# A change to a kernel

A Trainium2 kernel in raw Bass. Each change is traced through the code before it is run; then its result is given, and at the end why.

## The inputs

From the reference program:

~~~python
kernel_name = 'mk_gnn_resnorm_d4_gnn_r8_b8fc40'
~~~

The reference program's inputs, by name, type and shape:

~~~text
x: float32 [12500, 64]
src: int32 [200000]
dst: int32 [200000]
edge_attr_32: float32 [200000, 32]
edge_attr_64: float32 [200000, 64]
edge_attr_64_n2: float32 [200000, 64]
edge_attr_64_n3: float32 [200000, 64]
L0_gnn_Wq: float32 [64, 64]
L0_gnn_bq: float32 [64]
L0_gnn_Wk: float32 [64, 64]
L0_gnn_bk: float32 [64]
L0_gnn_Wv: float32 [64, 64]
L0_gnn_bv: float32 [64]
L0_gnn_Ws: float32 [64, 64]
L0_gnn_bs: float32 [64]
L0_gnn_Wg: float32 [192, 1]
L0_gnn_bg: float32 [1]
L0_gnn_ln_g: float32 [64]
L0_gnn_ln_b: float32 [64]
L0_gnn_prelu_a: float32 []
L1_gnn_W: float32 [64, 128]
L1_gnn_attn_l: float32 [2, 64]
L1_gnn_attn_r: float32 [2, 64]
L1_gnn_bn_gamma: float32 [64]
L1_gnn_bn_beta: float32 [64]
L2_gnn_W_msg: float32 [128, 64]
L2_gnn_W_q: float32 [128, 64]
L2_gnn_W_k: float32 [128, 64]
L2_gnn_W_out: float32 [64, 64]
L2_gnn_gamma: float32 [64]
L2_gnn_beta: float32 [64]
L3_gnn_msg_w1: float32 [2, 96, 64]
L3_gnn_msg_b1: float32 [2, 64]
L3_gnn_msg_w2: float32 [2, 64, 64]
L3_gnn_msg_b2: float32 [2, 64]
L3_gnn_upd_w1: float32 [128, 64]
L3_gnn_upd_b1: float32 [64]
L3_gnn_upd_w2: float32 [64, 64]
L3_gnn_upd_b2: float32 [64]
~~~

## The kernel

This version passes the check below. Parts that the changes do not touch are left out, as marked.

~~~python
from contextlib import ExitStack
import numpy as np
import concourse.bass as bass
from concourse import mybir
F32 = mybir.dt.float32
I32 = mybir.dt.int32
U32 = mybir.dt.uint32
U8 = mybir.dt.uint8
ALU = mybir.AluOpType
ACT = mybir.ActivationFunctionType
AX = mybir.AxisListType
P = 128
J = 28
G = 7
QUAD = 4
ENDS, LATE = (4, 3), 3
FD = 64
SYNC_HELPS = (0, 1, 2, 3)
# ... lines 19 to 24 stand in the diff
SKIPPED = 1.0e9
BC = ["L0_gnn_Wg", "L0_gnn_ln_g", "L0_gnn_ln_b", "L2_gnn_gamma", "L2_gnn_beta", "L3_gnn_msg_b1",
      "L3_gnn_msg_b2", "L3_gnn_upd_b2"]
def at(i, per, k):
    return i * per + k
def hold(e, sem, value, passed):
    e.wait_ge(sem, value)
    e.sem_inc(passed, 1)
def rows_of(i, b, size):
    return bass.ds(i * (2 * size) + b * size, size)
# ... lines 35 to 39 left out
class Program:
    def __init__(self, nc, ins, out, n_nodes, real_pp, ctx):
# ... lines 42 to 45 left out
        self.nodes_pp = ins["x"].shape[0] // P
        self.n_edges = P * self.edges_pp
        self.n_rows = P * self.nodes_pp
        self.chunks = self.edges_pp // J
        self.last = J - self.spare
        assert 0 < self.last <= J
        self.groups = self.nodes_pp // G
        assert self.chunks % 2 == 0 and self.groups % 2 == 0 and J % QUAD == 0
        self.find_rows, self.find_cols = ins["dst_table"].shape
        self.gather_width = (2 * FD, FD, FD, P)
        def dram(name, shape, dt=F32):
            return nc.dram_tensor(name, shape, dt).ap()
        n, e = self.n_rows, self.n_edges
        self.qv_table = dram("qv_table", [n, 2 * FD])
        self.k_table = dram("k_table", [n, FD])
        self.k_edges = dram("k_edges", [e, FD])
        self.row_at = dram("row_at", [self.chunks // 2, 2 * 2 * P], U32)
# ... lines 63 to 68 stand in the diff
        self.width = [h * (d + 2) if h else d for h, d in self.shape]
        self.sums = [dram(f"sums{k}", [e, w]) for k, w in enumerate(self.width)]
        def keep(name, shape, dt=F32):
            return ctx.enter_context(nc.sbuf_tensor(name, shape, dt))
        self.x = keep("x_now", [P, self.nodes_pp, FD])
        self.aux = keep("aux_now", [P, self.nodes_pp, FD])
        self.same = keep("same", [P, self.edges_pp])
        self.pen = keep("pen", [P, self.edges_pp])
        self.node = keep("node_number", [P, self.nodes_pp])
# ... lines 78 to 83 stand in the diff
        self.x_share = keep("x_share", [P, self.nodes_pp])
        self.mean_share = keep("mean_share", [P, self.nodes_pp])
        self.bias_share = keep("bias_share", [P, self.nodes_pp])
        self.skip_gate = keep("skip_gate", [P, self.nodes_pp])
        self.msg_bias = keep("msg_bias", [P, FD])
        self.eps = keep("eps", [P, 2])
        self.ident = keep("ident", [P, P])
# ... lines 91 to 94 left out
        self.first = keep("first_dst", [P, 1])
        self.first_index = keep("first_index", [P, 1], U32)
        self.fix_from = keep("fix_from", [P, 1], U32)
        self.fix_to = keep("fix_to", [P, 1], U32)
# ... lines 99 to 137 left out
def setup_phase(p, sems):
    nc, ins = p.nc, p.ins
    Q, T = p.find_rows // P, p.nodes_pp
    with ExitStack() as ctx:
        sb = lambda n, s, d=F32: ctx.enter_context(nc.sbuf_tensor(n, s, d))
        sem = lambda n: sems.enter_context(nc.semaphore(n))
# ... lines 144 to 157 left out
        zeroed, cut, added = sem("zeroed"), sem("cut"), sem("rows_added")
# ... lines 159 to 161 left out
        def _(e):
            with nc.allow_non_contiguous_dma(reason="one element of every table row"):
# ... lines 164 to 247 left out
def search_phase(p, sems):
    nc, ins = p.nc, p.ins
    W, T, groups = p.find_cols, p.nodes_pp, p.groups
# ... lines 251 to 254 left out
    with ExitStack() as ctx:
        sb = lambda n, s, d=F32: ctx.enter_context(nc.sbuf_tensor(n, s, d))
        sem = lambda n: sems.enter_context(nc.semaphore(n))
# ... lines 258 to 266 left out
        ends = sb("ends", [P, T])
# ... lines 268 to 286 left out
        s_end, s_endst, s_last, s_shifted = sem("s_end"), sem("s_endst"), sem("s_last"), sem("s_shifted")
        s_index, s_fix = sem("s_index"), sem("s_fix")
        s_xps, s_xt = sem("s_xps"), sem("s_xt")
        s_proj, s_taken = sem("s_proj"), sem("s_taken")
        s_outst = [sem(f"s_outst{u}") for u in range(outs)]
        stored = lambda u: 32 * len(batches[u::outs])
        aside = sb("aside_numbers", [p.chunks // 2, 2 * P], U32)
# ... lines 294 to 299 stand in the diff
        @block.sync
        def _(e):
            def late(to, of):
                e.dma_start(to, of).then_inc(p.late, 16)
                p.lates += 16
            load = lambda e, to, of: load_weight(p, e, to, of)
            for c in range(8, 24):
# ... lines 307 to 314 left out
            with nc.allow_non_contiguous_dma(reason="four short columns"):
# ... lines 316 to 328 left out
            with nc.allow_non_contiguous_dma(reason="short columns"):
                for n in range(2):
                    s = slice(n * FD, (n + 1) * FD)
# ... lines 332 to 338 left out
                    late(p.bn_affine[s, 1:2], column("L1_gnn_bn_beta"))
            for k in range(2):
                e.dma_start(p.er_edges.rearrange("(p j) f -> p (j f)", p=P)[:, k * p.edges_pp:(k + 1) * p.edges_pp],
                            p.zeros[:, 0:p.edges_pp]).then_inc(er_cleared, 16)
            e.wait_ge(s_end, 1)
            e.dma_start(p.end_table.rearrange("(p t) a -> p (t a)", p=P), ends[:, :]).then_inc(s_endst, 16)
            e.wait_ge(s_at, 1)
# ... lines 346 to 352 stand in the diff
                if t % G == 0:
                    after(e, s_counted, t // G - ring + 1)
                e.indirect_dma_start(picked[:, t % (ring * G), :], None, ins["dst_table"],
                                     bass.IndirectOffsetOnAxis(ap=p.row_u[:, t:t + 1], axis=0))\
                    .then_inc(s_got[t // G], 16)
            for u in range(outs):
                e.wait_ge(s_outst[u], stored(u))
            e.wait_ge(p.loaded, p.loads)
            for n in range(p.begun):
                e.indirect_dma_start(p.qv_tiles[n // J][:, n % J, :], None, p.qv_table,
                                     bass.IndirectOffsetOnAxis(ap=p.first_src[:, n:n + 1], axis=0))\
                    .then_inc(p.qv_gathered[n // J][n % J // QUAD], 16)
            e.indirect_dma_start(firsts[:, :], None, p.k_table,
                                 bass.IndirectOffsetOnAxis(ap=p.first_index[:, 0:1], axis=0)).then_inc(p.k_first, 16)
            for t in [*range(1, T), 0]:
# ... lines 368 to 370 left out
                if t == half:
                    e.wait_ge(s_endst, 16)
                    e.indirect_dma_start(fix_f[:, :], None, p.end_table,
                                         bass.IndirectOffsetOnAxis(ap=p.first_index[:, 0:1], axis=0))\
# ... lines 375 to 378 left out
                e.indirect_dma_start(p.k_edges, bass.IndirectOffsetOnAxis(ap=p.start_ix[:, t:t + 1], axis=0),
                                     k_all[:, t, :], None, bounds_check=p.n_edges - 1,
                                     oob_is_err=False).then_inc(p.k_sent, 16)
        @block.vector
        def _(e):
# ... lines 384 to 395 left out
            def ends_of(g):
                now = slice(g * G, (g + 1) * G)
                e.wait_ge(s_got[g], 16 * G)
                of = slice(g % ring * G, (g % ring + 1) * G)
# ... lines 400 to 403 left out
            def take(u):
                b, o, n = u // 2, u // 2 % outs, len(units[u])
                of = slice(2 * (u % 2), 2 * (u % 2) + n)
                to = slice(4 * (u % 2), 4 * (u % 2) + 2 * n)
                rows = slice(4 * u, 4 * u + 2 * n)
# ... lines 409 to 422 left out
            def indices(now):
                e.tensor_tensor(end_of_any[:, now], ends[:, now], starts[:, now], ALU.is_gt)
# ... lines 425 to 439 left out
            e.scalar_tensor_tensor(ends[:, 0:half], p.row[:, 0:half], float(W), count[:, 0:half], ALU.mult, ALU.add)
            e.drain()
            e.tensor_copy(starts[:, 1:half], ends[:, 0:half - 1])
            e.drain()
            indices(slice(1, half))
            for g in range(half // G, groups):
                taken_and_ends(g)
            e.scalar_tensor_tensor(ends[:, half:], p.row[:, half:], float(W), count[:, half:], ALU.mult, ALU.add)
            e.drain().then_inc(s_end, 1)
            e.sem_inc(s_last, 1)
            e.tensor_copy(starts[:, half:], ends[:, half - 1:T - 1])
# ... lines 451 to 454 left out
            indices(slice(half, T))
            indices(slice(0, 1))
# ... lines 457 to 466 left out
            e.tensor_tensor(p.degree[:, :], ends[:, :], starts[:, :], ALU.subtract)
            e.tensor_tensor(held_before[:, :], p.held_by[:, :], held_before[:, :], ALU.subtract)
            e.drain()
            e.scalar_tensor_tensor(p.degree[:, :], held_before[:, :], -float(p.spare), p.degree[:, :],
                                   ALU.mult, ALU.add)
            e.drain()
            e.tensor_tensor(p.degree[:, :], p.degree[:, :], p.real[:, :], ALU.mult)
            e.tensor_scalar(count[:, :], ends[:, :], -1.0, 0.0, ALU.add, ALU.max)
            e.drain()
# ... lines 476 to 482 stand in the diff
            e.reciprocal(p.mean_share[:, :], p.mean_share[:, :])
            e.drain()
            e.tensor_tensor(p.bias_share[:, :], p.mean_share[:, :], p.degree[:, :], ALU.mult)
            e.drain()
            e.tensor_tensor(p.mean_share[:, :], p.mean_share[:, :], p.live[:, :], ALU.mult)
            e.wait_ge(p.loaded, p.loads)
# ... lines 489 to 536 left out
        def _(e):
            e.wait_ge(p.x_in, 16 * 9)
            e.wait_ge(s_quartered, 1)
            def turn(b):
                after(e, s_xt, b - 1)
                for i in batches[b]:
                    two = p.x[:, 2 * i:2 * i + 2, :].rearrange("p n f -> p (n f)")
                    last = e.transpose(xt_ps[:, b % 2, i % QUAD, :], two, p.ident[:, :])
# ... lines 545 to 560 left out
            e.matmul(ps_b[:, 3, 0:1], shift[:, :], ends[:, T - 1:T], start=True, stop=True)
# ... lines 562 to 578 left out
        def _(e):
# ... lines 580 to 584 left out
            def store(b):
                o, rows = b % outs, slice(8 * b, 8 * b + 2 * len(batches[b]))
# ... lines 587 to 594 left out
class EdgePhase:
    def __init__(self, p, layer, ctx, gather_from, gather_into, parts=1, gathered=None, merged=False):
        nc = p.nc
        self.p, self.k = p, layer
        self.heads, self.depth = p.shape[layer]
        self.width = p.width[layer]
        self.rounds = p.chunks // 2
        self.gather_from, self.gather_into = gather_from, gather_into
        tag = f"edge{layer}"
        self.sb = lambda n, s, d=F32: ctx.enter_context(nc.sbuf_tensor(f"{tag}_{n}", s, d))
        self.ps = lambda n, s: ctx.enter_context(nc.psum_tensor(f"{tag}_{n}", s, F32))
        self.sem = lambda n: ctx.enter_context(nc.semaphore(f"{tag}_{n}"))
# ... lines 607 to 609 left out
        self.sums = [self.sb(f"sums{b}", [P, J, self.width]) for b in (0, 1)]
        self.index = [self.sb(f"ix{b}", [P, J], U32) for b in (0, 1)]
# ... lines 612 to 614 left out
        self.begun = gathered is not None
        self.gathered = gathered if self.begun else \
            [[self.sem(f"gathered{b}_{c}") for c in range(parts)] for b in (0, 1)]
# ... lines 618 to 625 left out
        self.cut, self.end = 0, J
        self.passed = self.sem("passed")
        self.opening = self.alone + 1
        self.sync_helps = layer in SYNC_HELPS
        self.scalar_step = 1 if layer in SCALAR_HELPS else 2 if layer in SCALAR_HELPS_SECOND else 0
        self.taken_off = 16 * (self.sync_helps + (self.scalar_step > 0))
        wide = p.gather_width[layer]
# ... lines 633 to 635 left out
        assert p.gather_width[layer] in (FD, P) and gather_from.shape[1] == wide
        if self.sync_helps:
            self.sync_rows = self.sb("sync_rows", [P, wide])
            self.sync_in, self.placed, self.last_in = self.sem("sync_in"), self.sem("placed"), self.sem("last_in")
            self.at_sync, self.at_sync_in = self.sb("at_sync", [1, P], U32), self.sem("at_sync_in")
        if self.scalar_step:
            self.scalar_rows_now = self.sb("scalar_rows", [P, wide])
            self.scalar_in, self.laid, self.other_in = self.sem("scalar_in"), self.sem("laid"), self.sem("other_in")
            self.at_scalar, self.at_scalar_in = self.sb("at_scalar", [1, P], U32), self.sem("at_scalar_in")
# ... lines 645 to 664 left out
    def in_bank(self, n):
        at_ = self.taken_of_bank
        self.taken_of_bank += n
        assert self.taken_of_bank <= 512
        return self.bank[:, at_:at_ + n]
    def sync(self, e, attrs, size=J):
        p = self.p
        out = p.sums[self.k].rearrange("(p j) f -> p j f", p=P)
        def load_index(b, now):
            e.dma_start(self.index[b][:, :], p.ins["src"][:, now]).then_inc(self.index_in[b], 16)
        def load(b, n):
            for tiles, of in attrs:
                e.dma_start(tiles[b], of[:, bass.ds(n * size, size), :]).then_inc(self.attr_in[b], 16)
        def store(b, now):
            e.dma_start(out[:, now, :], self.sums[b][:, :, :]).then_inc(self.stored[b], 16)
# ... lines 680 to 682 left out
        def turn(i, helped=False, helps_next=False, others=None):
            if helped:
                self.place(e, i, helps_next)
            for b in (0, 1):
# ... lines 687 to 692 left out
                load_index(b, bass.ds(i * (2 * J) + (2 + b) * J, J))
                hold(e, self.attr_free[b], at(i, 1, 1), self.passed)
                load(b, i * 2 + (2 + b))
                if helps_next:
# ... lines 697 to 700 left out
                    self.fetch(e, slice(b * P // 2, (b + 1) * P // 2), self.at_sync, self.sync_rows, self.sync_in)
                hold(e, self.ready[b], at(i, 1, 1), self.passed)
                store(b, rows_of(i, b, J))
        if self.sync_helps:
# ... lines 705 to 707 left out
            if self.scalar_step == 2:
                pairs = (self.rounds - 1 - self.opening) // 2
                assert self.opening + 2 * pairs == self.rounds - 1
# ... lines 711 to 724 left out
        for b in (0, 1):
# ... lines 726 to 731 left out
            e.dma_start(out[:, first + cut:first + J, :], self.sums[b][:, cut:J, :]).then_inc(self.stored[b], 16)
# ... lines 733 to 737 left out
        first = self.opening + self.scalar_step - 1
        return self.scalar_step > 0 and i in range(first, self.rounds - 1, self.scalar_step)
    def fetch(self, e, rows, numbers, to, landed):
        for first in range(rows.start, rows.stop, BATCH):
            now = slice(first, min(first + BATCH, rows.stop))
            _, starts = self.p.nc.values_load_multi_w_load_instructions(
                numbers[:, now],
                engines=[e.engine], min_val=0, max_val=self.row_bytes * (self.p.n_rows - 1),
                skip_runtime_bounds_check_because="src holds node numbers below n_nodes")
            for r, start in zip(range(now.start, now.stop), starts):
                e.dma_start(to[r:r + 1, :].bitcast(U8), self.flat_from[:, bass.ds(start, self.row_bytes)])\
                    .then_inc(landed, 16)
    def load_numbers(self, e, i, which, to, landed):
        now = slice(self.first_at + which * P, self.first_at + (which + 1) * P)
        e.dma_start(to[:, :], self.p.row_at[bass.ds(i, 1), now]).then_inc(landed, 16)
# ... lines 753 to 771 left out
    def fetch_rows(self, e, rows, ready=None):
# ... lines 773 to 778 left out
    def scalar_rounds(self, e, both):
# ... lines 780 to 787 left out
        first = self.opening - 1
        if self.scalar_step == 1:
            both(first, tell=16 * (first + 1),
                 rows=(slice(0, half), slice(half, whole)), ready=(first, 0, False))
            with e.Fori(first + 1, self.rounds - 2) as i:
                both(i, lay=(i, i - first, True),
                     rows=(slice(0, half), slice(half, whole)), ready=(i, i - first, True))
# ... lines 795 to 797 left out
        def two(i, k, tells, lays):
            both(i, lay=(i, k, True) if lays else None, tell=None if lays else 16 * (first + 1),
                 rows=(slice(0, quarter), slice(quarter, half)), ready=(i, k, lays))
            both(i + 1, tell=tells, rows=(slice(half, half + quarter), slice(half + quarter, whole)))
        pairs = (self.rounds - 2 - first) // 2
        assert first + 2 * pairs == self.rounds - 2
        two(first, 0, 16 * (first + 2), False)
        with e.Fori(1, pairs) as k:
            two(k * 2 + first, k, at(k, 16, 16 * (first + 2)), True)
        both(self.rounds - 2, lay=(self.rounds - 2, pairs, False))
    def store_cut(self, e):
        first, out = (2 * self.rounds - 1) * J, self.p.sums[self.k].rearrange("(p j) f -> p j f", p=P)
        e.wait_ge(self.cut_laid, 1)
        e.dma_start(out[:, first:first + self.cut, :], self.sums[1][:, 0:self.cut, :]).then_inc(self.stored[1], 16)
    def all_stored(self, b):
        return 16 * (self.rounds + (1 if b and self.cut else 0)) + 1
    def gpsimd(self, e):
# ... lines 815 to 817 left out
        for i in range(self.rounds):
            for b in (0, 1):
                n = 2 * i + b
                u = self.buffer(i, b)[0]
                now = self.index[b][:, :] if n >= len(self.gathered) else self.p.first_src[:, n * J:(n + 1) * J]
                if n >= len(self.gathered):
# ... lines 824 to 829 left out
                for j in range(last):
# ... lines 831 to 835 left out
                    landed = self.last_in if last_alone else self.other_in if other_alone else \
                        self.gathered[u][j * self.parts // J]
                    e.indirect_dma_start(self.gather_into(u, j), None, self.gather_from,
                                         bass.IndirectOffsetOnAxis(ap=now[:, j:j + 1], axis=0))\
# ... lines 840 to 846 left out
    def wait_part(self, e, i, b, c, placed=True):
        u, (times, per, more) = self.buffer(i, b)
        columns = 16 * J // self.parts
        if isinstance(i, int) and (i, b) == (self.rounds - 1, 1):
            spare = min(max((c + 1) * J // self.parts - self.p.last, 0), J // self.parts)
            if spare < J // self.parts:
                e.wait_ge(self.gathered[u][c], (times * per + more) * columns - 16 * spare)
            return
        off = self.taken_off
        if c < self.parts - 1 or not off:
            e.wait_ge(self.gathered[u][c], at(times, per * columns, more * columns))
            return
        if not self.begun:
            e.wait_ge(self.gathered[u][c], at(i, columns - off * b, columns - off * b))
        elif isinstance(i, int) and i < 2:
            e.wait_ge(self.gathered[u][c], (columns, columns - off, columns, 2 * columns - off)[2 * i + b])
        else:
            more = columns if b else -off
            if placed:
                e.wait_ge(self.gathered[u][c], at(i, columns - off * b, more))
            else:
                hold(e, self.gathered[u][c - 1], at(i, columns, columns * b), self.passed)
                hold(e, self.gathered[u][c], at(i, columns - off * b, more), self.passed)
# ... lines 870 to 903 left out
    def running_softmax(self, e, i, b, first=0, end=J):
        h, peak, score, now = self.heads, self.peak[b], self.score, slice(first, end)
        pen = self.p.pen[:, rows_of(i, b, J)] if (first, end) == (0, J) else \
            self.p.pen[:, (2 * i + b) * J + first:(2 * i + b) * J + end]
# ... lines 908 to 911 left out
        for n in range(0 if self.merged else h):
            e.tensor_tensor_scan(out=peak[:, n, 1 + first:1 + end], data0=pen, data1=score[:, n, now],
                                 initial=peak[:, n, first:first + 1], op0=ALU.add, op1=ALU.max)
        e.drain()
        e.tensor_tensor(self.weight_arg[:, :, now], score[:, :, now], peak[:, :, 1 + first:1 + end], ALU.subtract)
# ... lines 917 to 919 left out
        e.tensor_tensor(self.decay_arg[:, :, now], self.lag[:, :, now], peak[:, :, 1 + first:1 + end],
                        ALU.subtract).then_inc(self.to_exp, 1)
    def exponentials(self, e, i, b, decay, more=None):
        now = slice(0, J) if more is None else self.columns(more)
        weights = self.weights(b) if more is None else self.by_head(self.part(more))[:, :, self.depth, :]
        e.wait_ge(self.to_exp, at(i, 2, 1 + b + (more or 0)))
        rows = decay.shape[2]
# ... lines 927 to 935 left out
    def columns(self, more):
        return slice(self.cut, self.end) if more else slice(0, self.cut)
    def part(self, more):
        wide = 1 + (self.end - self.cut if more else self.cut)
# ... lines 940 to 955 left out
        now = self.part(more)[:, first:first + n, :].rearrange("p f j -> p (f j)")
# ... lines 957 to 959 left out
        now = self.val[b][:, first:first + n, :].rearrange("p f j -> p (f j)")
        return e.tensor_tensor_scan(out=now, data0=keep[:, 0:n, :].rearrange("p f j -> p (f j)"), data1=now,
                                    initial=0.0, op0=ALU.mult, op1=ALU.add)
    def lay_out(self, e, i, b):
# ... lines 964 to 966 left out
        if h:
            e.activation(self.sums[b][:, :, n:n + h], self.peak[b][:, :, 1:].rearrange("p h j -> p j h"), ACT.Copy)
        e.activation(self.sums[b][:, :, 0:n], self.val[b][:, :, 1:].rearrange("p f j -> p j f"), ACT.Copy)\
            .then_inc(self.ready[b], 1)
        e.drain().then_inc(self.val_free[b], 1)
    def lay_out_cut(self, e, how):
        n, h, cut = self.summed_rows, self.heads, slice(0, self.cut)
        e.wait_ge(self.stored[1], 16 * (self.rounds - 1) + 1)
        if h:
            how(self.sums[1][:, cut, n:n + h], self.peak[1][:, :, 1:1 + self.cut].rearrange("p h j -> p j h"))
        how(self.sums[1][:, cut, 0:n], self.part(0)[:, :, 1:].rearrange("p f j -> p j f"))\
            .then_inc(self.cut_laid, 1)
    def lay_out_first(self, e):
        i, n, h, cut = self.rounds - 1, self.summed_rows, self.heads, self.cut
        e.wait_ge(self.part_summed, 1 if cut else 2 * self.rounds)
        e.wait_ge(self.stored[1], 16 * i + 1)
        if h:
            e.activation(self.sums[1][:, cut:self.end, n:n + h],
                         self.peak[1][:, :, 1 + cut:1 + self.end].rearrange("p h j -> p j h"), ACT.Copy)
        e.activation(self.sums[1][:, cut:self.end, 0:self.split],
                     self.last_sums()[:, 0:self.split, 1:].rearrange("p f j -> p j f"), ACT.Copy)\
            .then_inc(self.ready[1], 1)
    def lay_out_rest(self, e):
        n, cut = self.summed_rows, self.cut
        e.wait_ge(self.stored[1], 16 * (self.rounds - 1) + 1)
        e.tensor_copy(self.sums[1][:, cut:self.end, self.split:n],
# ... lines 993 to 996 left out
class Chained:
    def __init__(self, ph, peaks_ps, turned_ps, sums_ps):
        self.ph, self.h, self.d, self.n = ph, ph.heads, ph.depth, ph.summed_rows
# ... lines 1000 to 1015 left out
    def gpsimd(self, e, drained=False):
        ph = self.ph
        if drained:
            e.drain()
        table = ph.p.sums[ph.k]
        for b in (0, 1):
            e.wait_ge(ph.stored[b], ph.all_stored(b))
        e.indirect_dma_start(self.row[:, :], None, table,
                             bass.IndirectOffsetOnAxis(ap=ph.p.fix_from[:, 0:1], axis=0)).then_inc(self.got, 16)
        e.wait_ge(self.fixed, 1)
        e.indirect_dma_start(table, bass.IndirectOffsetOnAxis(ap=ph.p.fix_to[:, 0:1], axis=0),
                             self.row[:, :], None, bounds_check=ph.p.n_edges - 1, oob_is_err=False)\
# ... lines 1028 to 1030 left out
        ph, p, h, n = self.ph, self.ph.p, self.h, self.n
# ... lines 1032 to 1069 left out
    def tensor(self, e):
# ... lines 1071 to 1083 left out
        for k in range(h):
            of = slice(k * (d + 1), (k + 1) * (d + 1))
            last = e.matmul(self.sums_ps[:, of], self.turned[:, k, :], self.carry[:, of], start=True, stop=True)
        last.then_inc(self.from_pe, 1)
def edge_phase_0(p):
    nc = p.nc
    rows = 17
    with ExitStack() as ctx:
        tiles = p.qv_tiles
        ph = EdgePhase(p, 0, ctx, p.qv_table, lambda b, j: tiles[b][:, j, :], J // QUAD, p.qv_gathered,
                       merged=True)
# ... lines 1095 to 1104 left out
        ph.split = 2 * rows
# ... lines 1106 to 1109 left out
        def _(e):
            e.wait_ge(p.k_first, 16)
            e.wait_ge(p.k_sent, 16 * p.nodes_pp)
# ... lines 1113 to 1120 left out
        def _(e):
# ... lines 1122 to 1126 left out
            def chunks(i):
                for b in (0, 1):
# ... lines 1129 to 1156 left out
                    sums = ph.val[b].rearrange("p f j -> p (f j)")
                    e.tensor_tensor_scan(out=sums, data0=decay_flat, data1=sums, initial=0.0,
# ... lines 1159 to 1171 left out
        def _(e):
            def turn_k(i, b, k):
                e.wait_ge(k_used, at(i, 2, k + 1))
                ph.wait_attrs(e, i if k < 2 else i + 1, b, 1)
                same = p.same[:, bass.ds(i * (2 * J) + k * J, J)]
# ... lines 1177 to 1204 left out
    rows = 17
    with ExitStack() as ctx:
        g = [ctx.enter_context(nc.sbuf_tensor(f"g{b}", [P, J, FD], F32)) for b in (0, 1)]
        ph = EdgePhase(p, 1, ctx, p.x_tables[0], lambda b, j: g[b][:, j, :], J // QUAD)
# ... lines 1209 to 1220 left out
        ph.split = FD + 1 + 17
# ... lines 1222 to 1311 left out
def edge_phase_2(p):
# ... lines 1313 to 1315 left out
    rows = 13
    with ExitStack() as ctx:
        se = [ctx.enter_context(nc.sbuf_tensor(f"se{b}", [P, J, P], F32)) for b in (0, 1)]
        ph = EdgePhase(p, 2, ctx, p.x_tables[1], lambda b, j: se[b][:, j, 0:FD], quads)
# ... lines 1320 to 1341 left out
        ph.split = 3 * rows
        ph.end = -(-p.last // QUAD) * QUAD
        ph.cut, ph.cut_laid, cut_summed = ph.end - 2 * QUAD, ph.sem("cut_laid"), ph.sem("cut_summed")
        def cut_decay(more):
            wide = 1 + (ph.end - ph.cut if more else ph.cut)
# ... lines 1347 to 1360 left out
        def _(e):
# ... lines 1362 to 1405 left out
            chunk(ph.rounds - 1, 1, ph.end // QUAD)
            chained.tensor(e)
        @block.scalar
        def _(e):
# ... lines 1410 to 1427 left out
            def chunk(i, b, before, last=False):
# ... lines 1429 to 1433 left out
                quads_now = ph.end // QUAD if last else quads
# ... lines 1435 to 1459 left out
        def _(e):
            e.sem_inc(scored, 2)
            ph.clear_carries(e)
            x_share = decay[:, 0, :, :].rearrange("p f j -> p (f j)")[:, 0:p.nodes_pp]
# ... lines 1464 to 1468 left out
            for first in range(0, p.nodes_pp, J):
                now = slice(first, min(first + J, p.nodes_pp))
# ... lines 1471 to 1477 left out
            def weigh(i, b, c):
# ... lines 1479 to 1481 left out
                now = slice(QUAD * c, QUAD * (c + 1))
# ... lines 1483 to 1501 left out
            def part_of_last(more):
                i, now = ph.rounds - 1, ph.columns(more)
# ... lines 1504 to 1527 left out
def edge_phase_3(p):
    nc = p.nc
    quads = J // QUAD
    with ExitStack() as ctx:
        g = [ctx.enter_context(nc.sbuf_tensor(f"hidden{b}", [P, J, P], F32)) for b in (0, 1)]
        ph = EdgePhase(p, 3, ctx, p.hidden_table, lambda b, j: g[b][:, j, :], quads)
# ... lines 1534 to 1540 left out
        ph.split = 4 * 16
        ph.end = -(-p.last // QUAD) * QUAD
        ph.cut, ph.cut_laid = ph.end - 2 * QUAD, ph.sem("cut_laid")
        def cut_mask(more):
            wide = 1 + (ph.end - ph.cut if more else ph.cut)
# ... lines 1546 to 1567 left out
        def _(e):
# ... lines 1569 to 1572 left out
            def both(i, lay=None, tell=None, rows=None, ready=None):
                if lay:
                    ph.lay_rows(e, *lay)
                for b in (0, 1):
                    light(i, b)
                    if rows:
                        half = (rows[b].start + rows[b].stop) // 2
                        ph.fetch_rows(e, slice(rows[b].start, half), None if b else ready)
                    ph.lay_out(e, i, b)
                    if rows:
                        ph.fetch_rows(e, slice(half, rows[b].stop))
# ... lines 1584 to 1589 left out
            for more in (0, 1):
                now = ph.columns(more)
# ... lines 1592 to 1596 left out
        def _(e):
# ... lines 1598 to 1624 left out
            for more in (0, 1):
                now, keep = ph.columns(more), cut_mask(more)
# ... lines 1627 to 1644 left out
class NodePhase:
    def __init__(self, p, layer, ctx, ends=(G,)):
        nc = p.nc
        T = p.nodes_pp
        sizes = [G] * ((T - sum(ends)) // G) + list(ends)
        assert sum(sizes) == T
        self.p, self.layer, self.groups, self.sizes = p, layer, len(sizes), sizes
        self.first = [sum(sizes[:g]) for g in range(len(sizes))]
        tag = f"node{layer}"
        self.sb = lambda n, s, d=F32: ctx.enter_context(nc.sbuf_tensor(f"{tag}_{n}", s, d))
        self.sem = lambda n: ctx.enter_context(nc.semaphore(f"{tag}_{n}"))
# ... lines 1656 to 1661 stand in the diff
        self.share = self.small(T * max(h, 1)).rearrange("p (t h) -> p t h", h=max(h, 1))
        self.mean, self.inverse = self.small(T), self.small(T)
        self.finished, self.out = self.sem("finished"), self.sem("out")
    def small(self, n):
        if self.room < n:
            self.bank, self.room = self.ps(f"small{self.banks}", [P, 512]), 512
            self.banks += 1
        self.room -= n
        return self.bank[:, 512 - self.room - n:512 - self.room]
    def now(self, g):
# ... lines 1672 to 1683 stand in the diff
            .then_inc(self.out, 16)
    def shares(self, e, g, heads, depth):
        now, share = self.now(g), self.share
        rows = self.rows[:, now, 0:heads * (depth + 1)].rearrange("p t (h d) -> p t h d", h=heads)
        e.reciprocal(share[:, now, :], rows[:, :, :, depth])
        e.drain()
        e.tensor_tensor(share[:, now, :], share[:, now, :], bcast(self.p.live[:, now], 2, heads), ALU.mult)
        e.drain()
        return rows[:, :, :, 0:depth]
class Norm:
    def __init__(self, ph, name, square):
        self.ph, self.square = ph, square
        sem = lambda n: ph.sem(f"{name}_{n}")
# ... lines 1697 to 1706 left out
        now = self.ph.now(g)
# ... lines 1708 to 1714 left out
        now = self.ph.now(g)
# ... lines 1716 to 1729 left out
    def act_scale(self, e, g, a):
        e.wait_ge(self.turned_over, g + 1)
        for t in range(self.ph.sizes[g]):
# ... lines 1733 to 1740 left out
class Product:
    def __init__(self, ph, name, wide, cols):
        self.ph, self.wide, self.cols = ph, wide, cols
# ... lines 1744 to 1747 left out
        sem = lambda n: ph.sem(f"{name}_{n}")
        self.given, self.turned, self.moved = sem("given"), sem("turned"), sem("moved")
        self.done, self.used = sem("done"), sem("used")
    def turn(self, e, g, tile):
        e.wait_ge(self.given, g + 1)
        after(e, self.moved, g)
        for t in range(self.ph.sizes[g]):
# ... lines 1755 to 1757 left out
    def move(self, e, g, how=ACT.Copy):
        e.wait_ge(self.turned, g + 1)
        after(e, self.done, g - 1)
        to, wide, n = self.tile_t[g % 2], self.wide, self.ph.sizes[g]
        one = min(n, QUAD)
        last = e.activation(to[0:wide, 0:one, :], self.t_ps[0:wide, 0, 0:one, :], how)
# ... lines 1764 to 1766 left out
    def multiply(self, e, g, w):
        e.wait_ge(self.moved, g + 1)
        after(e, self.used, g - 1)
        for t in range(self.ph.sizes[g]):
# ... lines 1771 to 1773 left out
    def result(self, e, g):
        e.wait_ge(self.done, g + 1)
        return self.h_ps[g % 2][:, 0:self.ph.sizes[g], :]
class PairProduct:
    def __init__(self, ph, name, banks=None, sizes=None):
        self.ph, self.sizes = ph, sizes or ph.sizes
# ... lines 1780 to 1782 left out
        sem = lambda n: ph.sem(f"{name}_{n}")
# ... lines 1784 to 1787 left out
    def turn(self, e, g, tile):
        e.wait_ge(self.given, g + 1)
        after(e, self.moved, g)
        n = self.sizes[g]
# ... lines 1792 to 1808 left out
    def result(self, e, g):
        e.wait_ge(self.done, g + 1)
        return self.h_ps[g % 2].rearrange("p k (u f) -> p (k u) f", u=2)[:, 0:self.sizes[g], :]
    def pairs(self, g):
        return (self.sizes[g] + 1) // 2
def node_phase_0(p):
    nc = p.nc
    T = p.nodes_pp
    with ExitStack() as ctx:
        ph = NodePhase(p, 0, ctx)
        groups = ph.groups
# ... lines 1820 to 1823 left out
        first, second = Norm(ph, "first", square), Norm(ph, "second", square)
# ... lines 1825 to 1828 left out
        times_attn = Product(ph, "attn", FD, 2)
        to_exp, from_exp = ph.sem("to_exp"), ph.sem("from_exp")
        to_clip, clipped = ph.sem("to_clip"), ph.sem("clipped")
        sent, er_ready, er_out = ph.sem("sent"), ph.sem("er_ready"), ph.sem("er_out")
        s_first, s_last = ph.sem("first"), ph.sem("last")
        block = ctx.enter_context(nc.Block(no_gpsimd_drain=True))
        @block.sync
# ... lines 1836 to 1841 stand in the diff
            e.wait_ge(ph.out, 16 * groups)
        @block.gpsimd
        def _(e):
            ph.gather(e)
            for t in range(T):
                if t % G == 0:
                    e.wait_ge(er_ready, t // G + 1)
                e.indirect_dma_start(p.er_edges, bass.IndirectOffsetOnAxis(ap=p.start_ix[:, t:t + 1], axis=0),
                                     er[:, t, :], None, bounds_check=p.n_edges - 1,
                                     oob_is_err=False).then_inc(sent, 16)
            e.wait_ge(er_out, 16 * groups)
            e.indirect_dma_start(first_er[:, :], None, p.er_table,
                                 bass.IndirectOffsetOnAxis(ap=p.first_index[:, 0:1], axis=0))\
# ... lines 1855 to 1950 left out
def node_phase_1(p):
    nc = p.nc
    T = p.nodes_pp
    ring = 3
    rows_n, nodes_n = float(p.n_rows), float(p.n_nodes)
    with ExitStack() as ctx:
        ph = NodePhase(p, 1, ctx, ENDS)
        groups = ph.groups
        firsts, seconds = [(n + 1) // 2 for n in ph.sizes], [n // 2 for n in ph.sizes]
# ... lines 1960 to 1974 left out
        fold_ps = ph.ps("fold_ps", [P, 4])
        norm = Norm(ph, "norm", ph.rows)
        weights, given, turned, moved = ph.sem("weights"), ph.sem("given"), ph.sem("turned"), ph.sem("moved")
        done, kept, counted = ph.sem("done"), ph.sem("kept"), ph.sem("counted")
        to_fold, folded, to_root, from_root = ph.sem("to_fold"), ph.sem("folded"), ph.sem("to_rt"), ph.sem("from_rt")
        affine, lit, back, taken = ph.sem("affine"), ph.sem("lit"), ph.sem("back"), ph.sem("taken")
        block = ctx.enter_context(nc.Block(no_gpsimd_drain=True))
# ... lines 1982 to 1987 stand in the diff
        def _(e):
            ph.gather(e)
            e.drain()
            for g in range(groups):
                x, root = p.x[:, ph.now(g), :], ph.var[:, ph.now(g)]
                e.wait_ge(norm.turned_over, g + 1)
# ... lines 1994 to 1996 left out
        def _(e):
            def turn(g):
                e.wait_ge(given, g + 1)
                after(e, moved, g)
                for t in range(ph.sizes[g]):
                    last = e.transpose(t_ps[:, t % 2, t // 2, :], agg[g % ring][:, t, :], p.ident[:, :])
                last.then_inc(turned, 1)
            def multiply(g):
# ... lines 2005 to 2007 left out
                one, two = firsts[g], seconds[g]
                e.matmul(to[:, 0:one, :], w_pair[:, 0, :], of[:, 0, 0:one, :], start=True, stop=False)
                e.matmul(to[:, 0:two, :], w_pair[:, 1, :], of[:, 1, 0:two, :], start=False, stop=True)\
# ... lines 2011 to 2024 left out
        def _(e):
            def move(g):
# ... lines 2027 to 2029 left out
                one, two = firsts[g], seconds[g]
                e.activation(to[:, 0, 0:one, :], t_ps[:, 0, 0:one, :], ACT.Copy)
                e.activation(to[:, 1, 0:two, :], t_ps[:, 1, 0:two, :], ACT.Copy).then_inc(moved, 1)
            def keep(g):
                e.wait_ge(done, g + 1)
                one = firsts[g]
                e.activation(held[:, g, 0:one, :], h_ps[g % 2][:, 0:one, :], ACT.Copy).then_inc(kept, 1)
# ... lines 2037 to 2048 left out
        def _(e):
            halves = (slice(0, FD), slice(FD, P))
# ... lines 2051 to 2055 left out
            for s, part, sign in zip(halves, (even, odd), (1.0, -1.0)):
# ... lines 2057 to 2063 left out
            def aggregate(g):
# ... lines 2065 to 2067 left out
                e.tensor_tensor(agg[g % ring][:, 0:ph.sizes[g], :].rearrange("p t (h d) -> p t h d", h=2), values,
                                bcast(share[:, ph.now(g), :], 3, FD), ALU.mult)
                e.drain().then_inc(given, 1)
            def count(g):
                e.wait_ge(kept, g + 1)
                two = seconds[g]
                e.bn_stats(stats[:, g, :], held[:, g, 0:two, :].rearrange("p k n -> p (k n)"))
                if g in unpaired:
                    e.bn_stats(stats[0:FD, groups + unpaired.index(g), :], held[0:FD, g, two, :])
# ... lines 2077 to 2105 left out
            def add_x(g):
                x = p.x[:, ph.now(g), :]
                e.wait_ge(back, g + 1)
                new = back_ps[g % 2].rearrange("p k (u f) -> p (k u) f", u=2)[:, 0:ph.sizes[g], :]
# ... lines 2110 to 2115 left out
def node_phase_2(p):
    nc = p.nc
    T = p.nodes_pp
    with ExitStack() as ctx:
        ph = NodePhase(p, 2, ctx, ENDS)
        groups = ph.groups
# ... lines 2122 to 2125 left out
        first, second = Norm(ph, "first", square), Norm(ph, "second", square)
# ... lines 2127 to 2134 left out
        block = ctx.enter_context(nc.Block(no_gpsimd_drain=True))
        @block.sync
        def _(e):
            e.wait_ge(w_zeroed, 1)
            for n in range(QUAD):
                for k in range(2):
                    e.dma_start(p.w3_e[n * 32:(n + 1) * 32, n * P + k * FD:n * P + (k + 1) * FD],
# ... lines 2142 to 2147 stand in the diff
            e.wait_ge(w_in, 16 * 2 * QUAD)
            for u in range(outs):
                e.wait_ge(stored[u], 16 * len(range(u, groups, outs)))
        @block.gpsimd
        def _(e):
            ph.gather(e)
            e.drain()
# ... lines 2155 to 2201 left out
        def _(e):
# ... lines 2203 to 2208 left out
            def aggregate(g):
# ... lines 2210 to 2212 left out
                e.tensor_tensor(agg[:, now, :], ph.rows[:, now, 0:FD], share[:, now, :].to_broadcast([P, ph.sizes[g], FD]),
# ... lines 2214 to 2224 left out
            def affine(g):
# ... lines 2226 to 2228 left out
                e.tensor_tensor(o, o, bcast(gamma, 1, ph.sizes[g]), ALU.mult)
# ... lines 2230 to 2233 left out
            def take_hidden(g):
                n = ph.sizes[g]
# ... lines 2236 to 2250 left out
def node_phase_3(p):
    nc = p.nc
    T = p.nodes_pp
    with ExitStack() as ctx:
        ph = NodePhase(p, 3, ctx, ENDS)
        groups = ph.groups
# ... lines 2257 to 2260 left out
        times_next = PairProduct(ph, "next", (times_out.t_ps, times_out.h_ps), ph.sizes[early:])
        turned_w = ph.sb("turned_w", [FD, 2, P])
        w_joint = ph.sb("w_joint", [P, FD])
        bias, out_bias = ph.small(FD), ph.small(FD)
        row_mean, bias_row = ph.sb("row_mean", [P, 2]), ph.sb("bias_row", [P, FD])
        w_turned, w_moved, w_done, w_ready = (ph.sem(n) for n in ("pre_turned", "pre_moved", "pre_done", "pre_ready"))
        block = ctx.enter_context(nc.Block(no_gpsimd_drain=True))
# ... lines 2268 to 2273 stand in the diff
        def _(e):
            ph.gather(e)
            e.drain()
        @block.tensor
        def _(e):
            for k in range(LATE):
# ... lines 2280 to 2308 left out
        def _(e):
# ... lines 2310 to 2315 left out
            for s in (slice(0, FD), slice(FD, P)):
# ... lines 2317 to 2321 left out
            for s in (slice(0, FD), slice(FD, P)):
# ... lines 2323 to 2331 left out
            def mean_hidden(g):
                now = ph.now(g)
                ph.wait_gathered(e, g)
                e.tensor_tensor(ph.rows[:, now, :], ph.rows[:, now, :], ph.share[:, now, :].to_broadcast([P, ph.sizes[g], P]), ALU.mult)
                e.drain().then_inc(times_w.given, 1)
                e.tensor_tensor(hidden[:, now, :], bcast(p.bias_share[:, now], 2, FD), bcast(bias, 1, ph.sizes[g]),
# ... lines 2338 to 2360 left out
def gnn_program(nc, ins, out, n_nodes, real_pp):
    with ExitStack() as top:
        p = Program(nc, ins, out, n_nodes, real_pp, top)
        with nc.reset_on_exit(), ExitStack() as sems:
# ... lines 2365 to 2368 left out
            p.firsts = sems.enter_context(nc.sbuf_tensor("k_firsts", [P, FD], F32))
            p.k_sent, p.k_first = (sems.enter_context(nc.semaphore(n)) for n in ("k_sent", "k_first"))
            p.begun = J + J // 2
            with ExitStack() as early:
# ... lines 2373 to 2375 left out
                p.node_i = early_sb("node_i", [P, p.nodes_pp], I32)
                p.lim_i = early_sb("lim_i", [P, 1], I32)
                p.before = early_sb("before", [P, P])
                p.att_cols = early_sb("att_cols", [FD, 4])
                p.b_nodes = early_sb("b_nodes", [P, 4 * FD])
                p.row = early_sb("found_row", [P, p.nodes_pp])
                p.row_u = early_sb("found_row_u", [P, p.nodes_pp], U32)
                p.held_by = early_sb("held_by", [P, p.nodes_pp])
# ... lines 2384 to 2402 left out
def laid_out(inputs, edges_pp, real_pp, nodes_pp, find):
    n_nodes, n_edges = inputs["x"].shape[0], inputs["src"].shape[0]
    arrays = {}
    def spread(a, spare):
        full = np.full((P * real_pp, *a.shape[1:]), spare, a.dtype)
        full[:n_edges] = a
# ... lines 2409 to 2411 left out
    for name, a in inputs.items():
        a = np.ascontiguousarray(a)
        if name == "x":
            full = np.zeros((P * nodes_pp, a.shape[1]), a.dtype)
# ... lines 2416 to 2427 left out
    ends = arrays["src"].reshape(P, edges_pp // (2 * J), 2 * J)[:, :, [2 * J - 1, 2 * J - 2]]
    arrays["src_aside"] = np.ascontiguousarray(ends.transpose(1, 2, 0)).reshape(edges_pp // (2 * J), 2 * P)
    return arrays
def kernel(**inputs):
    import concourse.bacc as bacc
    from concourse.bass_utils import run_bass_kernel_spmd
    n_nodes, n_edges = inputs["x"].shape[0], inputs["src"].shape[0]
    real_pp = -(-n_edges // P)
    edges_pp = -(-real_pp // (2 * J)) * 2 * J
    nodes_pp = -(-(n_nodes + 1) // (P * 2 * G)) * 2 * G
    arrays = laid_out(inputs, edges_pp, real_pp, nodes_pp, (P * HEADS, edges_pp // HEADS))
# ... lines 2439 to 2441 left out
    out = nc.dram_tensor("out_x", (P * nodes_pp, FD), F32, kind="ExternalOutput").ap()
# ... lines 2443 to 2445 left out
~~~

## The check

Each version is built for the chip and then run in the instruction-level simulator with its race detector on. The run must end, and the outputs must be finite and agree with the reference within bounds. A version can fail by a data race, a semaphore race, a deadlock, NaN or inf, wrong values, a read of memory that it has not written, or a refusal by the build. The simulator fills memory that was never written with NaN and refuses most reads of bytes that still belong to an earlier tile. The race detector takes semaphore waits and drains, with what follows from them, as order. Queue order serves between TensorE's matmuls and transposes, except in the row-tile case below; on another engine it does not order a compute instruction's write after an earlier compute instruction's read, whatever the distance. It also counts as data races, when nothing orders them, two engines on one PSUM bank and 32-partition quadrant, reads included; two matmuls from different row tiles of one tiling mode into one bank and quadrant; and two Pool instructions in which different Q7 cores both read or both write the same 16 partitions, the cores being counted from each operand's start partition. A wait on an engine's compute instruction covers its earlier compute instructions. Most reads of SBUF or PSUM bytes last written under another tensor's name are refused, padding included.

## Change 1, to the kernel above

~~~diff
--- before.py
+++ after.py
@@ -19,6 +19,7 @@
 SCALAR_HELPS = ()
 SCALAR_HELPS_SECOND = (0, 1, 3)
 BATCH = 32
+ENDS_ASIDE = 2
 BYTES = 4
 HEADS = 8
 FAR = -1.0e30
@@ -63,6 +64,7 @@
         self.er_table = dram("er_table", [n, 2])
         self.er_edges = dram("er_edges", [e, 2])
         self.end_table = dram("end_table", [n, 1])
+        self.end_rows = dram("end_rows", [P, ENDS_ASIDE], U32)
         self.x_tables = [dram(f"x_table{k}", [n, FD]) for k in (1, 2)]
         self.hidden_table = dram("hidden_table", [n, P])
         self.shape = [(4, 16), (2, 64), (1, 64), (0, 128)]
@@ -78,6 +80,7 @@
         self.end_index = keep("end_index", [P, self.nodes_pp + 2 * G], U32)
         self.start_ix = keep("start_ix", [P, self.nodes_pp], U32)
         self.first_src = keep("first_src", [P, 3 * J], U32)
+        self.ends_aside = keep("ends_aside", [1, ENDS_ASIDE * P], U32)
         self.live = keep("live", [P, self.nodes_pp])
         self.real = keep("real", [P, self.nodes_pp])
         self.degree = keep("degree", [P, self.nodes_pp])
@@ -294,6 +297,7 @@
         aside_f = sb("aside_f", [p.chunks // 2, 2, 2 * P])
         aside_at = sb("aside_at", [p.chunks // 2, 2, 2 * P], U32)
         s_aside, s_at, s_atst = sem("s_aside"), sem("s_at"), sem("s_atst")
+        s_rows, s_rowsst = sem("s_rows"), sem("s_rowsst")
         er_cleared, s_counted = sem("er_cleared"), sem("s_counted")
         s_quartered = sem("s_quartered")
         block = ctx.enter_context(nc.Block(no_gpsimd_drain=True))
@@ -346,7 +350,14 @@
             e.dma_start(p.row_at, aside_at.rearrange("r n f -> r (n f)")).then_inc(s_atst, 16)
             e.wait_ge(er_cleared, 32)
             e.wait_ge(p.late, p.lates)
+            e.wait_ge(s_rows, 1)
+            with nc.allow_non_contiguous_dma(reason="two short columns"):
+                e.dma_start(p.end_rows, p.end_index[:, T - ENDS_ASIDE:T]).then_inc(s_rowsst, 16)
+            e.wait_ge(s_rowsst, 16)
+            e.dma_start(p.ends_aside[:, :], p.end_rows.rearrange("p c -> (p c)").rearrange("(o n) -> o n", o=1))\
+                .then_inc(s_rowsst, 16)
             e.wait_ge(s_atst, 16)
+            e.wait_ge(s_rowsst, 32)
         @block.gpsimd
         def _(e):
             for t in range(T):
@@ -476,7 +487,7 @@
             e.tensor_scalar(p.live[:, :], p.degree[:, :], 0.0, None, ALU.is_gt)
             e.tensor_copy(p.end_index[:, 0:T], count[:, :])
             e.memset(p.end_index[:, T:], 0)
-            e.drain()
+            e.drain().then_inc(s_rows, 1)
             e.tensor_scalar(p.x_share[:, :], p.live[:, :], -1.0, 2.0, ALU.mult, ALU.add)
             e.tensor_scalar(p.mean_share[:, :], p.degree[:, :], 1e-8, None, ALU.add)
             e.drain()
@@ -1656,6 +1667,8 @@
         self.ps = lambda n, s: ctx.enter_context(nc.psum_tensor(f"{tag}_{n}", s, F32))
         self.rows = self.sb("rows", [P, T, p.width[layer]])
         self.gathered = [self.sem(f"gathered{g}") for g in range(self.groups)]
+        self.rows_in = self.sem("rows_in")
+        assert self.sizes[-1] > ENDS_ASIDE
         self.var = self.sb("var", [P, T])
         self.banks, self.room = 0, 0
         h = p.shape[layer][0]
@@ -1672,12 +1685,25 @@
         return slice(self.first[g], self.first[g] + self.sizes[g])
     def gather(self, e):
         for g in range(self.groups):
-            for t in range(self.first[g], self.first[g] + self.sizes[g]):
+            for t in range(self.first[g], min(self.first[g] + self.sizes[g], self.p.nodes_pp - ENDS_ASIDE)):
                 e.indirect_dma_start(self.rows[:, t, :], None, self.p.sums[self.layer],
                                      bass.IndirectOffsetOnAxis(ap=self.p.end_index[:, t:t + 1], axis=0))\
                     .then_inc(self.gathered[g], 16)
     def wait_gathered(self, e, g):
-        e.wait_ge(self.gathered[g], 16 * self.sizes[g])
+        last = g == self.groups - 1
+        e.wait_ge(self.gathered[g], 16 * (self.sizes[g] - (ENDS_ASIDE if last else 0)))
+        if last:
+            e.wait_ge(self.rows_in, 16 * ENDS_ASIDE * P)
+    def fetch_ends(self, e, g):
+        p, first = self.p, self.p.nodes_pp - ENDS_ASIDE
+        for batch in {0: range(0, 4), 1: (4,), 2: (5,), 3: (6,), 4: (7,)}.get(g, ()):
+            now = slice(batch * BATCH, (batch + 1) * BATCH)
+            _, ends = p.nc.values_load_multi_w_load_instructions(
+                p.ends_aside[:, now], engines=[e.engine], min_val=0, max_val=p.n_edges - 1,
+                skip_runtime_bounds_check_because="an end lies within the edges")
+            for r, end in zip(range(now.start, now.stop), ends):
+                e.dma_start(self.rows[r // ENDS_ASIDE:r // ENDS_ASIDE + 1, first + r % ENDS_ASIDE, :],
+                            p.sums[self.layer][bass.ds(end, 1), :]).then_inc(self.rows_in, 16)
     def store(self, e, g, table):
         e.wait_ge(self.finished, g + 1)
         e.dma_start(table.rearrange("(p t) f -> p t f", p=P)[:, self.now(g), :], self.p.x[:, self.now(g), :])\
@@ -1836,6 +1862,7 @@
         def _(e):
             er_table = p.er_table.rearrange("(p t) f -> p t f", p=P)
             for g in range(groups):
+                ph.fetch_ends(e, g)
                 ph.store(e, g, p.x_tables[0])
                 e.wait_ge(er_ready, g + 1)
                 e.dma_start(er_table[:, ph.now(g), :], er[:, ph.now(g), :]).then_inc(er_out, 16)
@@ -1982,6 +2009,7 @@
         @block.sync
         def _(e):
             for g in range(groups):
+                ph.fetch_ends(e, g)
                 ph.store(e, g, p.x_tables[1])
             e.wait_ge(ph.out, 16 * groups)
         @block.gpsimd
@@ -2142,6 +2170,7 @@
                                 p.ins["L3_gnn_msg_w1"][k, FD:FD + 32, :]).then_inc(w_in, 16)
             table = p.hidden_table.rearrange("(p t) f -> p t f", p=P)
             for g in range(groups):
+                ph.fetch_ends(e, g)
                 e.wait_ge(taken, g + 1)
                 e.dma_start(table[:, ph.now(g), :], hidden_out[g % outs][:, 0:ph.sizes[g], :])\
                     .then_inc(stored[g % outs], 16)
@@ -2268,6 +2297,7 @@
         @block.sync
         def _(e):
             for g in range(groups):
+                ph.fetch_ends(e, g)
                 ph.store(e, g, p.out)
             e.wait_ge(ph.out, 16 * groups)
         @block.gpsimd
~~~

### Trace

1. Hunks in order.
- Constant ENDS_ASIDE = 2.
- New DRAM tensor `end_rows` [128, 2] U32.
- New SBUF tensor `ends_aside` [1, 256] U32.
- Search phase: semaphores s_rows and s_rowsst.
- Search phase, sync: store of two columns of `end_index`, reload as one row, waits.
- Search phase, vector: a drain now increments s_rows.
- NodePhase: semaphore rows_in and an assert on the last size.
- `gather` stops at column T-2; `wait_gathered` lowers the last count and adds a wait on rows_in; new `fetch_ends`.
- Node phases 0 to 3: sync calls `ph.fetch_ends(e, g)` at the top of each group's trip.

2. Space and operands. `ends_aside` takes 256 × 4 = 1024 bytes per partition, and the DRAM tensor takes no SBUF. The DMAs run between SBUF and DRAM, which is legal from the sync queue. U32 goes to U32, and sums rows are F32 to F32 `rows`, so no cast is needed on a hardware queue. `p.sums[layer][bass.ds(end,1), :]` is [1, w], and `rows[r//2:r//2+1, first + r%2, :]` is one partition of w elements. The shapes agree.

3. Are the end numbers written before they are read? Vector writes `tensor_copy(p.end_index[:, 0:T], count)`, then the memset of the tail, then `e.drain().then_inc(s_rows, 1)`. The drain covers both writes. Sync waits `s_rows, 1`, then stores columns T-2 and T-1. `e.wait_ge(s_rowsst, 16)` precedes the load of `end_rows`; the Trainium skill's DMA page says a DMA that reads what an earlier one wrote needs that wait. The load takes the semaphore to 32, and `e.wait_ge(s_rowsst, 32)` closes it. The first DMA has reached 16 before the second is issued, so the two increments are never in flight together. Closed.

4. Does the new wait on s_rows form a cycle in the search phase? Sync reaches it after issuing `end_table`, `row_at` and the late loads. Gpsimd waits `s_endst, 16` at t == half, and that DMA is issued earlier on sync. The vector lines visible before the drain need s_got from gpsimd and `count`; lines 457 to 466 are left out. No printed line makes vector wait for a later sync instruction.

5. Index order. `end_rows` flattened as (p c) gives element r = 2p + c. The fetch uses partition r // 2 and column T - 2 + r % 2. For r = 0: partition 0, column T-2. For r = 129: partition 64, column T-1. For r = 255: partition 127, column T-1. These are the rows the indirect gather brought before. Batches 0..7 of 32 cover 0..255 exactly.

6. Counts. The last group in phases 1 to 3 has size 3 (ENDS = (4, 3)); gather issues one column, and `wait_gathered` asks for 16 × (3 - 2) = 16. In phase 0 the last size is 7, giving 5 columns and 80. rows_in asks for 16 × 2 × 128 = 4096, which equals 256 DMAs of 16. Only the full total is waited for, so a partial order of completions cannot meet it early.

7. When is each batch issued? The map is {0: batches 0 to 3, 1: batch 4, 2: batch 5, 3: batch 6, 4: batch 7}. At least five groups are needed; nodes_pp is a multiple of 14 and its value is not printed, so that part stays open. Batches 4 to 7 come on trips g = 1 to 4, each after the previous trip's `ph.store`, whose first line is `e.wait_ge(self.finished, g + 1)`. So the second half of the end rows is fetched only after group 0 is finished. Question: can group 0 finish without the last group's rows?

8. Phase 0. It uses two `Norm` objects taken per group and a store per group. The printed parts show nothing gathered over all groups before group 0 finishes, though much of the body is left out. Batch 7 would be issued after group 3 is finished and the last group would then proceed. No cycle is visible here.

9. Phase 1. The tables loaded include "L1_gnn_bn_beta" into `p.bn_affine`, so this layer has a batch norm over all nodes; `rows_n, nodes_n = float(p.n_rows), float(p.n_nodes)` are its totals. Per group: `aggregate(g)` forms `agg` from gathered values; tensor turns and multiplies; scalar `keep(g)` copies into `held[:, g, ...]`, a buffer that holds every group; vector `count(g)` waits `kept, g + 1` and runs `bn_stats` into `stats[:, g, :]`, with extra slots `groups + unpaired.index(g)`. Then come single fold semaphores to_fold and folded, and `fold_ps` [P, 4], then affine, lit, back. `add_x(g)` waits `back, g + 1` before x takes the new value, and the norm and store follow it.

10. Hand run of phase 1. Sync at g = 0 issues batches 0 to 3: 128 DMAs, rows_in rises to 2048. Sync then blocks in `store(e, 0, p.x_tables[1])` on finished >= 1. Vector aggregates groups 0, 1, ... up to the last but one. For the last it calls `wait_gathered`, which asks rows_in >= 4096. The value stays at 2048, since batch 4 sits behind the blocked store in sync's program. Without the last aggregate there is no kept for that group, no last `stats` entry, no fold, no affine, no `back` for group 0, no `add_x(0)`, no finished.

11. Could finished rise earlier? The stored data is `p.x[:, now(g), :]`, which layer 1 changes in `add_x`, after `back`. A batch norm needs the whole set of statistics, so its affine cannot precede the last group's `count`. The lines of `aggregate` that wait are left out, but it reads `ph.rows` and must take the helper's wait; skipping it would be a race in the passing code. Nobody else issues batches 4 to 7. The cycle is sync → finished(0) → fold → last group's rows → sync.

12. Remaining places. Phase 2 waits `taken, g + 1` and phase 3 waits finished per group; neither prints a statistic over all groups. Sync's read of `sums` follows the edge phase's end; the closing lines of `Chained.gpsimd` are left out. `values_load_multi_w_load_instructions` is used as in the passing `fetch`, with 32 values per batch.

13. Weighing. The search phase additions are ordered and the indices and counts agree. The phase 1 cycle holds on every schedule: only the DMAs for 2048 of 4096 increments are issued before sync waits on a group whose batch norm needs the rest. The forecast is a hang in node phase 1.

Verdict before the run: it deadlocks (chance of passing: 8 in 100).

### Result

The version deadlocked.

~~~text
DeadlockException: Deadlock detected!
simulate(): machine quiescent with 18 timeline(s) still parked — deadlock:
  core 0 I-22730: parked on SemWait { wait: SyncWait { sync_type: semaphore, id: 213, ant_name: Some("node1_finished"), wait_mode: sem_ge_imm, wait_value: Some(1), wait_reg: None }, receive_overhead_ns: 0 }
  core 0 I-23952: parked on SemWait { wait: SyncWait { sync_type: semaphore, id: 219, ant_name: Some("node1_norm_turned_over"), wait_mode: sem_ge_imm, wait_value: Some(1), wait_reg: None }, receive_overhead_ns: 35 }
  core 0 I-24162: parked on SemWait { wait: SyncWait { sync_type: semaphore, id: 222, ant_name: Some("node1_given"), wait_mode: sem_ge_imm, wait_value: Some(15), wait_reg: None }, receive_overhead_ns: 12 }
[cut]
~~~

## Trying a fix

Steps 10 and 11 found it: `node1_finished` parked at 1 is sync's `store`, ahead of batch 4; `node1_given` parked at 15 is the group that `wait_gathered` withholds. The message is cut. Phase 1 must issue all eight batches before its first store.

~~~diff
--- before.py
+++ after.py
@@ -2011,4 +2011,5 @@
             for g in range(groups):
                 ph.fetch_ends(e, g)
+            for g in range(groups):
                 ph.store(e, g, p.x_tables[1])
             e.wait_ge(ph.out, 16 * groups)
~~~

All 256 row loads now precede the first wait on `finished`, so `rows_in` can reach 4096 and the last group can enter the statistics. No count or space changes. Phase 0 has already run with the spread batches. Phases 2 and 3 keep them; much of their bodies is left out, so a dependence of an early group on the last one there remains the main risk, though none is printed. Chance of passing: 85 in 100.

The patched version passed the check.

The run confirms that the cycle in node phase 1 is gone and that phases 2 and 3 end with their fetches still spread; the patched version was not run on a chip. The patch cures the fault. It gives up only layer 1's interleaving of batches 4 to 7 with the first stores. The fold's dependence on the last group rests on left-out lines.

## Why change 1 failed

A queue held by a wait cannot issue what that wait depends on. The rule follows from the order of sync's program, and layer 1's batch norm makes the first group's result depend on the last group's rows. Before the change `gather` issued every row from the Pool queue with no wait on a group's result between them, so sync's stores could not hold any row back. The Trainium skill's page on debugging hangs names unsatisfiable semaphore waits as a cause of hangs, so a chip would hang too (not run).

The trace in hindsight. The forecast of a hang was right, and steps 10 and 11 decided it. Step 7 is too broad in one place: phase 2's sync has no `ph.store` and waits on `taken` instead, as step 12 says. Steps 9 and 11 rested on left-out lines for the fold and for the wait in `aggregate`; the parked waits bear them out, and so does the pass of the patched version. Step 7's open group count is settled for layer 1: at least fifteen groups, so the map's five trips exist. Step 4's doubt about a cycle in the search phase closes, since the run reached node phase 1. So does step 8's, since phase 0 staggers its fetches and was passed. The patched version's pass also bears out step 12 for phases 2 and 3.

To carry over. When loads are spread over the trips of a queue that also waits for each group's result, check whether any of those results needs a load that stands after its wait, as under a batch norm, where every group's result needs all groups' data. Each load must stand before the first wait on that queue that depends on it, or be issued from a queue that this wait does not hold.
